# A change to a kernel

A Trainium2 kernel in raw Bass. Each change is traced through the code before it is run; then its result is given, and at the end why.

## The inputs

From the reference program:

~~~python
kernel_name = 'mk_decoder_preln_d4_seqx_r8_a1d446'
~~~

The reference program's inputs, by name, type and shape:

~~~text
x: float32 [8, 256, 128]
ctx_1024: float32 [8, 256, 128]
mask_BxS_ik0: int32 [8, 256]
mask_Bx1xSxS2_ff0: float32 [8, 1, 256, 256]
L0_attn_wq: float32 [128, 128]
L0_attn_wk: float32 [128, 128]
L0_attn_wv: float32 [128, 128]
L0_attn_wo: float32 [128, 128]
L0_attn_norm1_w: float32 [128]
L0_attn_norm2_w: float32 [128]
L0_attn_w1: float32 [512, 128]
L0_attn_w2: float32 [128, 512]
L0_attn_w3: float32 [512, 128]
L0_xattn_Wq: float32 [128, 128]
L0_xattn_bq: float32 [128]
L0_xattn_Wk: float32 [128, 128]
L0_xattn_bk: float32 [128]
L0_xattn_Wv: float32 [128, 128]
L0_xattn_bv: float32 [128]
L0_xattn_Wo: float32 [128, 128]
L0_xattn_bo: float32 [128]
L0_ffn_router_w: float32 [8, 128]
L0_ffn_router_b: float32 [8]
L0_ffn_temperature: float32 [1]
L0_ffn_wg: float32 [8, 128, 256]
L0_ffn_wp: float32 [8, 128, 256]
L0_ffn_wo: float32 [8, 256, 128]
L1_attn_qkv_w: float32 [384, 128]
L1_attn_qkv_b: float32 [384]
L1_attn_proj_w: float32 [128, 128]
L1_attn_proj_b: float32 [128]
L1_xattn_wq: float32 [128, 128]
L1_xattn_wk: float32 [128, 128]
L1_xattn_wv: float32 [128, 128]
L1_xattn_wo: float32 [128, 128]
L1_xattn_bq: float32 [128]
L1_xattn_bk: float32 [128]
L1_xattn_bv: float32 [128]
L1_xattn_bo: float32 [128]
L1_ffn_w_gate: float32 [512, 128]
L1_ffn_w_up: float32 [512, 128]
L1_ffn_w_down: float32 [128, 512]
L2_attn_Wqkv: float32 [384, 128]
L2_attn_bqkv: float32 [384]
L2_attn_gq: float32 [128]
L2_attn_gk: float32 [128]
L2_attn_Wout: float32 [128, 128]
L2_attn_bout: float32 [128]
L2_attn_gout: float32 [128]
L2_xattn_Wq: float32 [128, 1024]
L2_xattn_bq: float32 [1024]
L2_xattn_Wk: float32 [128, 1024]
L2_xattn_bk: float32 [1024]
L2_xattn_Wv: float32 [128, 1024]
L2_xattn_bv: float32 [1024]
L2_xattn_Wo: float32 [1024, 128]
L2_xattn_bo: float32 [128]
L2_ffn_gate_w: float32 [128, 8]
L2_ffn_gate_b: float32 [8]
L2_ffn_w1: float32 [8, 128, 256]
L2_ffn_b1: float32 [8, 256]
L2_ffn_w2: float32 [8, 128, 256]
L2_ffn_b2: float32 [8, 256]
L2_ffn_wg: float32 [8, 256, 256]
L2_ffn_bg: float32 [8, 256]
L2_ffn_w3: float32 [8, 256, 128]
L2_ffn_b3: float32 [8, 128]
L3_attn_qkv_w: float32 [384, 128]
L3_attn_proj_w: float32 [128, 128]
L3_attn_proj_b: float32 [128]
L3_xattn_Wq: float32 [128, 128]
L3_xattn_bq: float32 [128]
L3_xattn_Wk: float32 [128, 128]
L3_xattn_bk: float32 [128]
L3_xattn_Wv: float32 [128, 128]
L3_xattn_bv: float32 [128]
L3_xattn_Wo: float32 [128, 128]
L3_xattn_bo: float32 [128]
L3_ffn_w1: float32 [512, 128]
L3_ffn_b1: float32 [512]
L3_ffn_w2: float32 [128, 512]
L3_ffn_b2: float32 [128]
~~~

## The kernel

This version passes the check below. Parts that the changes do not touch are left out, as marked.

~~~python
import itertools
from contextlib import ExitStack, contextmanager
import numpy as np
import concourse.bass as bass
from concourse import mybir
P = 128
SEQS, SEQ, D = 8, 256, 128
TILES = SEQS * SEQ // P
PT = 4
PAIR = PT * P
PAIRS = TILES // PT
HEADS, HD = 16, 8
GROUPS = 4
Q_PARTS, K_PARTS = (0, 0, 1, 1, 0, 2), (0, 1, 0, 1, 2, 0)
AUG, STRIDE = len(Q_PARTS), 8
# ... lines 16 to 40 left out
class Core:
    def __init__(self, nc, ctx, layout, ks):
# ... lines 43 to 55 left out
        self.ps = ctx.enter_context(nc.psum_tensor("ps", [P, 8, 512], F32))
# ... lines 57 to 59 left out
        self.maxs = sb("maxs", [P, 2, 2, P], BF16)
# ... lines 61 to 126 left out
                setup(v, Link(v, C.sem("vector_step")))
# ... lines 128 to 177 left out
def norm_pair(v, L, C, i, xn, ready):
    moments(v, L, C, [C.xt(i, t) for t in range(PT)])
    rsqrt(v, L, C, C.rstd[:, 0:PT], C.mv[:, 0:PT, 1], LN_EPS)
    for t in range(PT):
        v.tensor_scalar(xn[:, t, :], C.xt(i, t), C.mv[:, t, 0:1], C.rstd[:, t:t + 1],
                        ALU.subtract, ALU.mult).then_inc(ready, 1)
# ... lines 184 to 216 left out
def centre_pair(v, C, m, xn, ready):
    for t in range(PT):
        n = m * PT + t
        v.tensor_scalar(xn[:, t, :], C.x[:, n * D:(n + 1) * D], C.mv[:, n, 0:1], C.rstd[:, n:n + 1],
                        ALU.subtract, ALU.mult).then_inc(ready, 1)
# ... lines 222 to 225 left out
def split_rows(g, L, parts, middle, rest, row):
    L(g.tensor_copy(parts, row))
    L(g.tensor_tensor(rest, row, parts, ALU.subtract))
    L(g.tensor_copy(middle, rest))
    L(g.tensor_tensor(rest, rest, middle, ALU.subtract))
# ... lines 231 to 241 left out
class Place:
    def __init__(self, tau, window, jobs):
        self.tau, self.window, self.jobs = tau, window, jobs
        self.n, self.t = divmod(tau, window)
    def job(self, t, ahead, first=0):
        n, rest = divmod(self.tau - t, self.window)
        return n + ahead if rest == 0 and first <= n + ahead < self.jobs else None
    def early(self, second, t):
        if self.tau == second:
            return 1
        n, rest = divmod(self.tau - t, self.window)
        return n + 2 if rest == 0 and 0 <= n < self.jobs - 2 else None
def attend8(C, k, ks, packed, *, cross, rope=False, causal=False, boundary=None, inner=None):
    nc, w, ps, S = C.nc, C.weights(k), C.ps, C.sem
    kk, V, maxs = C.keys, C.values, C.maxs
    GP, WINDOW = HEADS // 2, HEADS
    SLOTS = PAIRS * WINDOW
# ... lines 259 to 272 left out
    after = (lambda m: min(m, 2) + 1) if rope else (lambda m: (not normed) + (m == PAIRS - 1))
    with ExitStack() as ctx:
# ... lines 275 to 280 left out
        rest = rotc[:, :, 1, :] if rope else sb("rest", [P, 2, PAIR])
        q_parts = sb("q_parts", [P, 2, 3, PAIR], BF16)
        k_parts = sb("k_parts", [P, 2, 3, PAIR], BF16)
        table = sb("table", [P, 1])
        qs = sb("qs", [P, 2, GP, PAIR], BF16)
        qm = sb("qm", [P, 2, SEQ], BF16)
        probs = sb("probs", [P, RING, 2, 2, SEQ])
        pv = sb("pv", [P, 2, SEQ])
        sums = sb("sums", [P, 2, 2, 4])
        att = sb("att", [P, 2 * PT, D])
        attT = sb("attT", [P, PAIR])
        rstd = sb("rstd", [P, 2 * KINDS, TILES]) if rope else None
        scale_of = lambda kind, i: rstd[:, kind, i:i + 1] if rope else C.rstd[:, i:i + 1]
        shift_of = lambda kind, i: rstd[:, KINDS + kind, i:i + 1] if rope else C.shift[:, i:i + 1]
        if masked:
            shape = [P, P] if causal else [P, 2, 2, 2 * SEQ]
            maskT, turnedT = (sb(n, shape, BF16) for n in ("maskT", "turnedT"))
            maskQ = sb("maskQ", [P, SEQ] if causal else shape)
            masked_scores = sb("masked_scores", [P, 2, 2, SEQ], BF16)
        if boundary is not None:
            rowwise, columnwise = boundary
            bnd = sb("bnd", [P, PAIRS, PAIR], I32)
            bndf = sb("bndf", [P, PAIR])
            idx = sb("idx", [P, PAIR])
            bndc = sb("bndc", [P, TILES], I32)
            bndcf = sb("bndcf", [P, TILES])
            upto = sb("upto", [P, P])
            idxc = sb("idxc", [P, TILES])
        half = [slice(64 * j, 64 * j + 64) for j in range(2)]
        kvT = lambda m, a=0, b=PAIR: C.ctxT[:, m * PAIR + a:m * PAIR + b] if cross else hT[:, a:b]
        xp = lambda m: C.x[:, m * PAIR:(m + 1) * PAIR]
        slot = lambda s: (s // WINDOW, s % WINDOW // GP, s % GP)
        parts = lambda m, n, part: (q_parts, k_parts)[n][:, m % 2, part, :]
        def parts_free(eng, m, n):
            if m == 2:
# ... lines 316 to 321 stand in the diff
        def rope_bank(m, n):
            return ROPE_BANKS[0 if m else n]
        def masks_made(eng, m, name):
            if causal:
                eng.wait_ge(S("mask_ready"), 1 if name == "maskT" else 3)
            elif m:
                eng.wait_ge(S("mask_ready"), 8 * m)
            else:
                eng.wait_ge(S(f"first_{name}"), 4)
        def turn_masks(sp, m):
            masks_made(sp, m, "maskT")
            part = lambda one: one[:, :] if causal else one[:, m % 2, :, :]
            sp.dma_start(part(turnedT)[half[0]], part(maskT)[half[1]]).then_inc(S("turned_maskT"), 16)
            sp.dma_start(part(turnedT)[half[1]], part(maskT)[half[0]]).then_inc(S("turned_maskT"), 16)
        def lay_keys(eng, m):
            eng.wait_ge(S("k_parts"), m + 1)
            if m >= 2:
                eng.wait_ge(S("p_ready"), WINDOW * (m - 1))
            for part_slot, part in enumerate(K_PARTS):
                eng.dma_start(kk[part_slot:P:STRIDE, m % 2, :, :], parts(m, 1, part)).then_inc(S("k_laid"), 16)
        def lay_queries(eng, m):
            eng.wait_ge(S("q_parts"), m + 1)
            if m == 1:
                eng.wait_ge(S("rows_cleared"), 32)
            else:
                eng.wait_ge(S("max_in_q"), WINDOW * (m - 1))
            for part_slot, part in enumerate(Q_PARTS):
                eng.dma_start(qs[part_slot:P:STRIDE, m % 2, :, :], parts(m, 0, part)).then_inc(S("q_laid"), 16)
        with C.turn() as block:
            @block.sync
            def _(sp):
                at = ks.index(k)
                if boundary is not None:
                    sp.dma_start(bnd[:, 0, :], rowwise[0:1, 0:PAIR].to_broadcast([P, PAIR]))\
                      .then_inc(S("first_boundary"), 16)
                    sp.dma_start(bndc[:, :], columnwise).then_inc(S("columns_loaded"), 16)
                if at + 1 < len(ks):
                    load_weights(C, sp, ks[at + 1], packed)
                for j in range(2):
                    r = slice(AUG + j, P, STRIDE)
                    sp.dma_start(qs[r, 1, :, :], bcast(C.c("zeros").bitcast(BF16)[r], 1, [P // STRIDE, GP, PAIR]))\
                      .then_inc(S("rows_cleared"), 16)
                if boundary is not None:
                    for m in range(1, PAIRS):
                        sp.dma_start(bnd[:, m, :], rowwise[0:1, m * PAIR:(m + 1) * PAIR].to_broadcast([P, PAIR]))\
                          .then_inc(S("boundary_loaded"), 16)
                if causal:
                    turn_masks(sp, 0)
                for m in range(PAIRS):
                    if m:
                        lay_keys(sp, m)
                    if boundary is not None:
                        turn_masks(sp, m)
                    if m:
                        lay_queries(sp, m)
# ... lines 377 to 385 stand in the diff
                def first(m, n):
                    parts_free(g, m, n)
                    L(g.tensor_copy(parts(m, n, 0), full[:, n, :]))
                def remainder(m, n):
                    if not rope:
                        g.wait_ge(S(("q_full", "k_full")[n]), m + 1)
                    L(g.tensor_tensor(rest[:, n, :], full[:, n, :], parts(m, n, 0), ALU.subtract))
                def second(m, n):
                    if not rope:
                        parts_free(g, m, n)
                    L(g.tensor_copy(parts(m, n, 1), rest[:, n, :]))
                def third(m, n):
                    g.tensor_tensor(parts(m, n, 2), rest[:, n, :], parts(m, n, 1), ALU.subtract)\
                     .then_inc(S(("q_parts", "k_parts")[n]), 1)
                if causal:
                    g.tensor_copy(maskT[:, :], C.c("causalT")).then_inc(S("mask_ready"), 1)
                    g.memset(maskQ[:, 0:P], 0.0).then_inc(S("mask_ready"), 1)
                    g.tensor_scalar(maskQ[:, P:SEQ], C.c("iota"), C.c("position")[:, 0:1], NEG, ALU.is_gt, ALU.mult)\
                     .then_inc(S("mask_ready"), 1)
                if boundary is not None:
                    g.tensor_scalar(upto[:, :], C.c("causalT"), 0.0, None, ALU.is_ge).then_inc(S("columns_ready"), 1)
                    g.wait_ge(S("columns_loaded"), 16)
                    g.tensor_copy(bndcf[:, :], bndc[:, :]).then_inc(S("columns_ready"), 1)
                g.wait_ge(C.weights_loaded[k], 32)
                if rope:
                    g.wait_ge(S("first_full"), 1)
                    first(0, 1)
                remainder(0, 1)
                second(0, 1)
                third(0, 1)
                if boundary is not None:
                    g.wait_ge(S("ranks_ready"), 2)
                    for b in range(2):
                        for kt in range(2):
                            g.tensor_scalar(maskT[:, 0, b, kt * SEQ:(kt + 1) * SEQ], idx[:, b * SEQ:(b + 1) * SEQ],
                                            C.c("position")[:, kt:kt + 1], NEG, ALU.is_lt, ALU.mult)\
                             .then_inc(S("first_maskT"), 1)
                if rope:
                    stages = [(rotate, 3, 16, 1), (first, 3, 16, 1), (remainder, 4, 17, 1), (second, 4, 17, 1),
                              (third, 5, 18, 1), (rotate, 6, 19, 0), (first, 6, 19, 0), (remainder, 7, 20, 0),
                              (second, 7, 20, 0), (third, 8, 21, 0)]
                else:
# ... lines 428 to 437 stand in the diff
                            for kt in range(2):
                                m = p.job(1 + 2 * b + kt, 1, 1)
                                if m is not None:
                                    if b == kt == 0:
# ... lines 442 to 456 stand in the diff
                    if not rope:
# ... lines 458 to 471 stand in the diff
            def _(v):
                L = Link(v, S("vector_step"))
                def norms(a, b):
                    if not rope:
                        yield from norm_steps(v, L, C, a, b, done=S("rstd_ready"))
                        return
                    n = b - a
                    mean, var = C.mv[:, a:b, 0], C.mv[:, a:b, 1]
                    na, nv = (t[:, 0:KINDS * n].rearrange("p (k n) -> p k n", n=n) for t in C.nwt)
                    scale, shift = rstd[:, 0:KINDS, a:b], rstd[:, KINDS:2 * KINDS, a:b]
                    for t in range(a, b):
                        yield L.tick(v.bn_stats(C.stats[:, t, :], C.x[:, t * D:(t + 1) * D]))
                    L.settle()
                    for t in range(a, b):
                        yield L.tick(v.bn_aggr(C.mv[:, t, :], C.stats[:, t, :]))
                    L.settle()
                    yield L.tick(v.tensor_scalar(nv[:, 0, :], var, LN_EPS, None, ALU.add))
                    yield L.tick(v.tensor_scalar(nv[:, 1, :], var, 1.0 + LN_EPS, LN_EPS * LN_EPS, ALU.mult, ALU.add))
                    L.settle()
                    yield L.tick(v.tensor_scalar(scale.bitcast(I32), nv.bitcast(I32), -0.5, 1597463007.0,
                                                 ALU.mult, ALU.add))
                    for _ in range(3):
                        L.settle()
                        yield L.tick(v.scalar_tensor_tensor(na, scale, -0.5, scale, ALU.mult, ALU.mult))
                        L.settle()
                        yield L.tick(v.tensor_tensor(na, na, nv, ALU.mult))
                        L.settle()
                        yield L.tick(v.scalar_tensor_tensor(scale, na, 1.5, scale, ALU.add, ALU.mult))
                    L.settle()
                    yield v.scalar_tensor_tensor(shift, bcast(mean, 1, [P, KINDS, n]), -1.0, scale, ALU.mult, ALU.mult)\
                        .then_inc(S("rstd_ready"), 1)
                def ranks(m):
                    if m:
                        v.wait_ge(S("boundary_loaded"), 16 * (PAIRS - 1))
                        if m == 1:
                            v.wait_ge(S("first_maskT"), 4)
                            v.wait_ge(S("first_maskQ"), 4)
                        else:
                            v.wait_ge(S("mask_ready"), 8 * (m - 1))
                    else:
                        v.wait_ge(S("first_boundary"), 16)
                    yield L.tick(v.tensor_copy(bndf[:, :], bnd[:, m, :]))
                    L.settle()
                    for b in range(2):
                        cols = slice(b * SEQ, (b + 1) * SEQ)
                        yield v.tensor_tensor_scan(idx[:, cols], bndf[:, cols], C.c("zeros"), 0.0, ALU.add, ALU.add)\
                            .then_inc(S("ranks_ready"), 1)
                def first_masks():
                    v.wait_ge(S("ends_ps"), 1)
                    v.tensor_copy(idxc[:, :], ps[:, BANK_M + 1, 0:TILES]).then_inc(S("ends_ready"), 1)
                    v.wait_ge(S("ends_ready"), 1)
                    for b in range(2):
                        for qt in range(2):
                            v.tensor_scalar(maskQ[:, 0, b, qt * SEQ:(qt + 1) * SEQ], w("places"),
                                            idxc[:, 2 * b + qt:2 * b + qt + 1], NEG, ALU.is_gt, ALU.mult)\
                             .then_inc(S("first_maskQ"), 1)
                def values(m):
                    bv = w("bv").rearrange("p (h d) -> p h d", d=HD)
                    v.wait_ge(S("v_proj"), m + 1)
# ... lines 531 to 546 stand in the diff
                            n = (qt + 1) * P if causal else SEQ
                            one = maskQ[:, SEQ - n:SEQ] if causal else maskQ[:, m % 2, b, qt * SEQ:(qt + 1) * SEQ]
                            for j in range(2):
                                ins = v.tensor_tensor_reduce(out=masked_scores[:, j, qt, 0:n],
                                                             in0=ps[:, BANK_M + j, qt * SEQ:qt * SEQ + n], in1=one,
                                                             scale=-1.0, scalar=3.0e38, op0=ALU.add, op1=ALU.min,
                                                             accum_out=nm[:, j, qt:qt + 1])
                        ins.then_inc(S("m_used"), 1)
                    else:
                        v.tensor_reduce(nm, ps[:, BANK_M:BANK_M + 2, :].rearrange("p j (t n) -> p j t n", t=2), AX.X,
                                        ALU.max, negate=True).then_inc(S("m_used"), 1)
                def add_max(s):
                    m, b, gp = slot(s)
                    v.wait_ge(S("maxT_ready"), s + 1)
                    if s >= 2:
                        v.wait_ge(S("p_ready"), s - 1)
                    v.tensor_tensor(qm[:, s % 2, :], qs[:, m % 2, gp, b * SEQ:(b + 1) * SEQ], C.psb(BANK_T)[:, 0:SEQ],
                                    ALU.add).then_inc(S("max_in_q"), 1)
                def turned(n, col):
                    return ps[:, BANK_T, SEQ:2 * SEQ].rearrange("p (t j e) -> p t j e", t=2, e=32)[:, :, :, col]
                def invert(g):
                    v.wait_ge(S("pv_turned"), g + 1)
                    return L.tick(v.reciprocal(sums[:, g % 2, :, :], turned(g, HD)))
                def normalise(g, inverted):
                    m, b, h0 = g // (2 * GROUPS), g // GROUPS % 2, (g % GROUPS) * 4 * HD
                    if m >= 2:
                        v.wait_ge(S("attT_ps"), m - 1)
                    t0 = m % 2 * PT + 2 * b
                    dst = att[:, t0:t0 + 2, h0:h0 + 4 * HD].rearrange("p t (j d) -> p t j d", d=HD)
                    L.upto(inverted)
                    v.tensor_tensor(dst, turned(g, slice(0, HD)), bcast(sums[:, g % 2, :, :], 3, [P, 2, 4, HD]),
                                    ALU.mult).then_inc(S("normalised"), 1)
                def rotate(m, n, a, angles):
                    v.wait_ge(S("qk_proj"), 4 * m + 2 * (1 - n) + a + 1)
                    if m:
# ... lines 582 to 584 left out
                def split_query():
# ... lines 586 to 590 left out
                    L(v.tensor_tensor(rest[:, 0, :], full[:, 0, :], parts(0, 0, 0), ALU.subtract))
                    L(v.tensor_copy(parts(0, 0, 1), rest[:, 0, :]))
                    v.tensor_tensor(parts(0, 0, 2), rest[:, 0, :], parts(0, 0, 1), ALU.subtract)\
# ... lines 594 to 625 left out
                for p in places:
                    s = p.tau
                    if boundary is not None:
                        m = p.job(0, 1, 1)
                        if m is not None:
                            side = ranks(m)
                    if s == (4 if boundary is not None else 0):
                        side = norms(2 * PT if rope else AHEAD, TILES)
                    if s == SLOTS:
                        side = norms_for_next(v, L, C, S("added"), PAIRS - 1, rows=inner, mean_square=rope)
                    for n, t in enumerate(KEYS_AT):
                        if s == t + 1 and t == KEYS_AT[0]:
                            copy_key(GP // 2 + n)
                    if 0 <= s < SLOTS:
                        maximum(s)
                    for n, t in enumerate(KEYS_AT):
                        if s == t + 1 and t != KEYS_AT[0]:
                            copy_key(GP // 2 + n)
                    next(side, None)
                    if 0 <= s - 1 < SLOTS:
                        add_max(s - 1)
                    if rope:
                        for n, a, t, angles in ((1, 0, 1, "cosK"), (1, 1, 2, "sinK"),
                                                (0, 0, 3, "cosK"), (0, 1, 4, "sinK")):
                            m = p.early(t, t + 13)
                            if m is not None:
                                rotate(m, n, a, angles)
                    next(side, None)
                    g, odd = divmod(s - 6, 2)
                    if odd or not 0 <= g < SLOTS // 2:
                        g = None
                    if g is not None:
                        inverted = invert(g)
                    next(side, None)
# ... lines 660 to 669 stand in the diff
                            if m >= 2:
                                v.wait_ge(S("pv_ready"), 2 * GROUPS * (m - 1))
                            values(m)
                    m = p.job(ADD, -1)
                    if m is not None:
                        v.wait_ge(S("out_ready"), m + 1)
                        if rope:
                            v.wait_ge(S("xn_kept"), PT * (m + 1))
                        if inner is not None:
                            v.tensor_tensor(inner[:, m * PAIR:(m + 1) * PAIR],
                                            xn[:, m * PT:(m + 1) * PT, :].rearrange("p t d -> p (t d)"),
                                            ps[:, BANK_B, :], ALU.add).then_inc(S("added"), 1)
                        else:
                            v.wait_ge(S("bo_added"), m + 1)
                            v.tensor_tensor(xp(m), xp(m), ps[:, BANK_B, :], ALU.add).then_inc(S("added"), 1)
                    if p.t == 12 or boundary is not None and p.t == 3 and s < SLOTS:
                        drain(side)
                v.wait_ge(S("added"), PAIRS)
            @block.scalar
            def _(a):
                L = Link(a, S("scalar_step"))
                a.activation(table[:, :], C.c("ones")[:, 0:1], ACT.Exp)
                a.wait_ge(C.weights_loaded[k], 32)
                def exps(s):
                    a.wait_ge(S("p_ready"), s + 1)
                    if s >= RING:
                        a.wait_ge(S("pv_ready"), (s - RING) // 2 + 1)
                    if causal:
                        a.activation(probs[:, s % RING, :, 0, :], ps[:, BANK_P:BANK_P + 2, 0:SEQ], ACT.Exp,
                                     scale=HD ** -0.5)
                        a.activation(probs[:, s % RING, :, 1, P:SEQ], ps[:, BANK_P:BANK_P + 2, SEQ + P:2 * SEQ],
                                     ACT.Exp, scale=HD ** -0.5).then_inc(S("probs_ready"), 1)
                    else:
                        a.activation(probs[:, s % RING, :, :, :].rearrange("p j t n -> p j (t n)"),
# ... lines 704 to 724 left out
                def whole(m, n):
                    a.wait_ge(S(("q_proj", "k_proj")[n]), m + 1)
                    if m:
                        a.wait_ge(S(("q_parts", "k_parts")[n]), m)
                    a.activation(full[:, n, :], ps[:, BANK_A if m or not n else BANK_B, :], ACT.Identity,
                                 bias=w(("bq", "bk")[n]))
# ... lines 731 to 746 left out
                else:
                    for t in range(PT):
                        centre(0, t, 0, xn[:, t, :], "xn_ready")
                    whole(0, 1)
                    first(0, 1)
                    turned_in(0)
                    whole(0, 0)
# ... lines 754 to 758 left out
                for p in places:
                    s = p.tau
# ... lines 761 to 768 left out
                    if 0 <= s - 2 < SLOTS:
                        exps(s - 2)
                    g, odd = divmod(s - 5, 2)
                    if not odd and 0 <= g < SLOTS // 2:
# ... lines 773 to 776 left out
                    if rope:
                        for t in range(PT):
# ... lines 779 to 783 left out
                            m = p.job(2 + t, 1, 2)
                            if m is not None:
                                centre(m, t, 0, xn[:, m * PT + t, :], "xn_kept")
                        m = p.job(VALUES_COPY, 1, 1)
# ... lines 788 to 791 left out
                    else:
# ... lines 793 to 801 left out
                        for n, second_pair, t in ((1, 1, 10), (0, 5, 20)):
                            m = p.early(second_pair, t)
                            if m is not None:
                                whole(m, n)
# ... lines 806 to 808 left out
                    m = p.job(ATT_COPY, -1)
# ... lines 810 to 813 left out
            def _(pe):
# ... lines 815 to 822 left out
                              skip_group_check=True).then_inc(S("ends_ps"), 1)
                def write_mask(bank, m, b, mask, turned):
                    for out, own in ((0, True), (1, False), (1, True), (0, False)):
                        j = out if own else 1 - out
                        one = (mask if own else turned)[half[j]]
                        dst = ps[half[out], bank + j, :]
                        if causal:
                            dst = dst.rearrange("p (c n) -> p c n", n=P)[:, 0:4:3, :]
                            one = bcast(one, 1, [64, 2, P])
                        else:
                            one = one[:, m % 2, b, :]
                        pe.matmul(dst, C.identb[half[j], half[j]], one, start=True, stop=False, skip_group_check=True)
                def max_scores(s):
                    m, b, gp = slot(s)
                    if s < GP:
                        pe.wait_ge(S("q_ready"), gp + 1)
                        key_copied(pe, gp)
                    if s == 0:
                        pe.wait_ge(S("v_ready"), 1)
                        if rope:
                            pe.wait_ge(S("rotated"), 4)
                    if s % WINDOW == 0:
                        if m:
                            pe.wait_ge(S("k_laid"), 96 * m)
                            pe.wait_ge(S("q_laid"), 96 * m)
                        if boundary is not None and s == 0:
                            pe.wait_ge(S("ends_ready"), 1)
                    if s:
                        pe.wait_ge(S("m_used"), s)
                    for qt in range(2):
                        q0, c = b * SEQ + qt * P, qt * SEQ
                        n = (qt + 1) * P if causal else SEQ
                        for j in range(2):
                            mm = pe.matmul(ps[:, BANK_M + j, c:c + n], qs[half[j], m % 2, gp, q0:q0 + P],
                                           kk[half[j], m % 2, gp, b * SEQ:b * SEQ + n], start=True, stop=True)
                    mm.then_inc(S("m_ready"), 1)
                def turn_max(s):
                    pe.wait_ge(S("maxs_ready"), s + 1)
                    for qt in range(2):
                        mm = pe.transpose(C.psb(BANK_T)[:, qt * P:(qt + 1) * P], maxs[:, s % 2, qt, :], C.identb[:, :])
                    mm.then_inc(S("maxT_ready"), 1)
                def prob_scores(s):
                    m, b, gp = slot(s)
                    pe.wait_ge(S("max_in_q"), s + 1)
                    if s:
                        pe.wait_ge(S("probs_ready"), s)
                    if s % WINDOW == 0 and (boundary is not None or causal and s == 0):
                        masks_made(pe, m, "maskT")
                        pe.wait_ge(S("turned_maskT"), 32 * (m + 1))
                    if masked:
                        write_mask(BANK_P, m, b, maskT, turnedT)
                    for kt in range(2):
                        k0, c = b * SEQ + kt * P, kt * SEQ
                        for c0, c1 in ([(0, SEQ)] if not causal else [(0, P), (P, SEQ)][kt:]):
                            for j in range(2):
                                mm = pe.matmul(ps[:, BANK_P + j, c + c0:c + c1], kk[half[j], m % 2, gp, k0:k0 + P],
                                               qm[half[j], s % 2, c0:c1],
                                               start=not masked, stop=True, skip_group_check=True)
                    mm.then_inc(S("p_ready"), 1)
                def weigh_values(g, kt):
                    m, b = g // (2 * GROUPS), g // GROUPS % 2
                    if kt == 0:
                        pe.wait_ge(S("probs_ready"), 2 * g + 2)
                        if g % (2 * GROUPS) == 0:
                            pe.wait_ge(S("v_ready"), m + 1)
                        if g:
                            pe.wait_ge(S("pv_copied"), g)
                    q0 = P if causal and kt else 0
                    for j in range(4):
                        mm = pe.matmul(ps[32 * j:32 * j + 32, BANK_V, q0:SEQ],
                                       V[:, m % 2 * PT + 2 * b + kt, (g % GROUPS) * 4 + j, :],
                                       probs[:, (2 * g + j // 2) % RING, j % 2, kt, q0:SEQ],
                                       start=kt == 0, stop=kt == 1, skip_group_check=causal,
                                       tile_position=(0, 32 * j))
                    if kt == 1:
                        mm.then_inc(S("pv_ready"), 1)
                def turn_values(s, g):
                    pe.wait_ge(S("maxs_ready"), min(s, SLOTS))
                    if s > SLOTS:
                        pe.wait_ge(S("max_in_q"), SLOTS)
                        pe.wait_ge(S("normalised"), g)
                    pe.wait_ge(S("pv_copied"), g + 1)
                    for t in range(2):
                        mm = pe.transpose(ps[:, BANK_T, SEQ + t * P:SEQ + (t + 1) * P], pv[:, g % 2, t * P:(t + 1) * P],
                                          C.ident)
                    mm.then_inc(S("pv_turned"), 1)
                def place_key(gp):
                    bank = KEY_BANKS[gp]
                    if gp == 0:
                        pe.wait_ge(S("k_parts"), 1)
                    if bank == FIRST_V:
                        pe.wait_ge(S("v_ready"), 1)
                    if bank in KEY_BANKS[:gp]:
                        key_copied(pe, gp - 1 - KEY_BANKS[:gp][::-1].index(bank))
                    for part in range(3):
                        mm = pe.matmul(ps[:, bank, :], C.lay[:, 1, part, gp, :], parts(0, 1, part), start=part == 0,
                                       stop=part == 2)
                    mm.then_inc(S("keys_placed"), 1)
                def place_query(gp):
                    bank = QUERY_BANKS[gp]
                    if gp == 0:
                        pe.wait_ge(S("q_parts"), 1)
                        pe.wait_ge(S("hT_ready"), 2) if rope else pe.wait_ge(S("q_full"), 1)
                    elif bank in KEY_BANKS:
                        key_copied(pe, KEY_BANKS.index(bank))
                    elif rope:
                        pe.wait_ge(S("rotated"), 2)
                    else:
                        pe.wait_ge(S("k_full"), 1)
                    if bank in QUERY_BANKS[:gp]:
                        pe.wait_ge(S("q_ready"), gp - QUERY_BANKS[:gp][::-1].index(bank))
                    for part in range(3):
                        mm = pe.matmul(ps[:, bank, :], C.lay[:, 0, part, gp, :], parts(0, 0, part),
                                       start=part == 0, stop=part == 2)
                    mm.then_inc(S("queries_placed"), 1)
                def project(m, bank, wt, src, done):
                    pe.matmul(ps[:, bank, :], w(wt), src, start=True, stop=True).then_inc(S(done), 1)
# ... lines 940 to 957 left out
                def beside(p):
                    for i in range(PT):
                        m = p.job(VALUES[i], 1, 1)
# ... lines 961 to 1018 left out
                    for i in range(2):
                        m = p.job(ATT[i], -1)
                        if m is None:
                            continue
                        if i == 0:
                            pe.wait_ge(S("normalised"), 2 * GROUPS * (m + 1))
# ... lines 1025 to 1030 left out
                    for t in range(PT):
                        m = p.job(OUT[t], -1)
# ... lines 1033 to 1059 left out
                for p in places:
                    s = p.tau
                    side = beside(p)
                    g, odd = divmod(s - 6, 2)
                    if not odd and 0 <= g < SLOTS // 2:
                        turn_values(s, g)
                    if 0 <= s - 1 < SLOTS:
# ... lines 1067 to 1070 left out
                    if 0 <= g < SLOTS // 2:
# ... lines 1072 to 1074 left out
                    if 0 <= s + 1 < SLOTS:
                        max_scores(s + 1)
                    if 0 <= s - 1 < SLOTS:
# ... lines 1078 to 1088 left out
    nc, w, ps = C.nc, C.weights(k), C.ps
# ... lines 1090 to 1103 left out
                L = Link(v, C.sem("vector_step"))
# ... lines 1105 to 1201 left out
class Sorting:
    def __init__(self, C, name, nth, experts, sb):
# ... lines 1204 to 1209 left out
        self.before = sb("before", [P, P])
# ... lines 1211 to 1216 left out
        self.rows_of = sb("rows_of", [P, SLICES], I32)
# ... lines 1218 to 1240 left out
    def constants(self, g):
# ... lines 1242 to 1245 left out
        g.tensor_tensor(self.spread[:, :, :], bcast(first, 1, [P, E, E]), bcast(first, 2, [P, E, E]), ALU.subtract)\
         .then_inc(ready, 1)
        g.wait_ge(ready, 3)
        g.tensor_tensor(self.before_b[:, :], self.before[:, :], C.ident, ALU.subtract).then_inc(ready, 1)
        g.tensor_scalar(self.lower[:, :, :], self.spread[:, :, :], 0.0, 1.0, ALU.max, ALU.min).then_inc(ready, 1)
    def ranks(self, pe, bank):
        S, n, ps = self.C.sem, TILES * 8, self.C.ps
# ... lines 1253 to 1260 left out
    def places(self, v, L, bank, table_bank):
        C, S, E, G = self.C, self.C.sem, 8, 2 * TILES
        n, W, ps = TILES * E, HALVES * SLICES, self.C.ps
# ... lines 1264 to 1298 left out
        v.tensor_scalar(self.rows_of[:, :], self.owner[:, 1, :], C.c("position")[:, 0:1], None, ALU.add)\
# ... lines 1300 to 1306 left out
        C, S = self.C, self.C.sem
# ... lines 1308 to 1311 left out
        S, G, W, ps = self.C.sem, 2 * TILES, HALVES * SLICES, self.C.ps
# ... lines 1313 to 1321 left out
        C, S = self.C, self.C.sem
# ... lines 1323 to 1332 left out
    def weights(self, sp, j):
        row = sp.value_load(self.rows_of[0:1, j:j + 1], min_val=0, max_val=7 * P)
# ... lines 1335 to 1337 left out
        C, S = self.C, self.C.sem
# ... lines 1339 to 1348 left out
        C, S = self.C, self.C.sem
# ... lines 1350 to 1356 left out
        C, S = self.C, self.C.sem
# ... lines 1358 to 1361 left out
def norm_all(v, L, C, xn, normed):
    def even(a, b):
        for n in range(a, b, 2):
            v.tensor_scalar(xn[:, n, :], C.x[:, n * D:(n + 1) * D], C.mv[:, n, 0:1], C.rstd[:, n:n + 1],
                            ALU.subtract, ALU.mult).then_inc(C.sem("xn_even"), 1)
# ... lines 1367 to 1390 left out
    S = C.sem
# ... lines 1392 to 1451 left out
                L = Link(v, C.sem("vector_step"))
                for t in range(TILES):
                    self.add(v, L, t)
def sinkhorn_moe(C, k, ks, packed):
    nc, w, ps = C.nc, C.weights(k), C.ps
    E, FT, ROUNDS, N = 8, 2, 3, SLICE
    LOGITS, RANKS, TABLE = 7, 6, 5
    with ExitStack() as ctx:
# ... lines 1460 to 1478 left out
        with C.turn() as block:
# ... lines 1480 to 1497 left out
            def _(v):
# ... lines 1499 to 1510 left out
                for r in range(ROUNDS):
# ... lines 1512 to 1515 left out
                    v.tensor_tensor(la[:, :, :], la[:, :, :], bcast(mx, 2, [P, TILES, E]), ALU.subtract)\
# ... lines 1517 to 1520 left out
                    v.tensor_tensor(packed_la[:, :, :].rearrange("p t (b e) -> p b t e", e=E), la4,
                                    bcast(st[:, 3, :].rearrange("p (b t) -> p b t", t=2), 3, [P, SEQS, 2, E]),
                                    ALU.subtract).then_inc(S("rows_done"), 1)
# ... lines 1524 to 1528 left out
                    L(v.tensor_tensor(stT[:, 3:4], stT[:, 0:1], stT[:, 2:3], ALU.subtract))
# ... lines 1530 to 1637 left out
def top2_moe(C, k, ks, packed):
    nc, w, ps = C.nc, C.weights(k), C.ps
    E, FT, N = 8, 2, SLICE
    LOGITS, RANKS, TABLE = 7, 6, 5
    with ExitStack() as ctx:
# ... lines 1643 to 1655 left out
        with C.turn() as block:
# ... lines 1657 to 1667 left out
            def _(v):
# ... lines 1669 to 1676 left out
                v.tensor_tensor(gap[:, 0, :], top[:, 1, :], top[:, 0, :], ALU.subtract).then_inc(S("gap_ready"), 1)
# ... lines 1678 to 1780 left out
    nc, w, ps = C.nc, C.weights(k), C.ps
# ... lines 1782 to 1832 left out
                L = Link(v, C.sem("vector_step"))
# ... lines 1834 to 2031 left out
    nc, w, ps = C.nc, C.weights(k), C.ps
# ... lines 2033 to 2078 left out
                L = Link(v, C.sem("vector_step"))
# ... lines 2080 to 2288 left out
def block_attention(C, k, ks, packed):
    nc, w, ps = C.nc, C.weights(k), C.ps
# ... lines 2291 to 2293 left out
    with ExitStack() as ctx:
# ... lines 2295 to 2317 left out
        with C.turn() as block:
# ... lines 2319 to 2329 left out
            def _(v):
                L = Link(v, C.sem("vector_step"))
# ... lines 2332 to 2343 left out
                def pair(m):
# ... lines 2345 to 2358 left out
                    v.tensor_tensor(heads4(shifted[:, r, :, :]), q, bcast(mx[:, r, :, :], 3, [P, PT, HEADS, HD]),
                                    ALU.subtract).then_inc(S("shifted"), 1)
# ... lines 2361 to 2476 left out
    nc, w, ps = C.nc, C.weights(k), C.ps
# ... lines 2478 to 2512 left out
                L = Link(v, C.sem("vector_step"))
# ... lines 2514 to 2677 left out
def int8_ffn(C, k, ks, packed, out):
    nc, w, ps = C.nc, C.weights(k), C.ps
# ... lines 2680 to 2682 left out
    with ExitStack() as ctx:
# ... lines 2684 to 2709 left out
        with C.turn() as block:
            S = C.sem
            @block.vector
            def _(v):
                L = Link(v, S("vector_step"))
                def whole_max(n, src):
                    v.tensor_reduce(rowmax[:, n:n + 1], src, AX.X, ALU.max).then_inc(S("row_max"), 1)
# ... lines 2717 to 2731 left out
                for n in range(HALF):
                    v.tensor_scalar(xn[:, n, :], C.x[:, n * D:(n + 1) * D], C.mv[:, n, 0:1], C.rstd[:, n:n + 1],
                                    ALU.subtract, ALU.mult).then_inc(S("xn_low"), 1)
# ... lines 2735 to 2749 left out
                whole_max(0, xmax[:, :])
# ... lines 2751 to 2759 left out
                whole_max(1, hmax[:, :])
# ... lines 2761 to 2873 left out
def wide_attention(C, k, ks, packed, maskd):
    nc, w, S, ps = C.nc, C.weights(k), C.sem, C.ps
    DK, M = 64, 8
    SLOTS = SEQS * M
# ... lines 2878 to 2881 left out
    with ExitStack() as ctx:
# ... lines 2883 to 2890 left out
        V = sb("v", [P, 2, 2, M * P])
# ... lines 2892 to 2894 left out
        nm = sb("nm", [P, 2, 4])
# ... lines 2896 to 2902 left out
        places = [Place(tau, M, SEQS) for tau in range(-2 * M, SLOTS + 2 * M)]
        def projected(tau):
            n, t = divmod(tau, M)
            m = n + (t >= QK)
            return (m if 0 <= m < SEQS else None), (t - QK) % M
        with C.turn() as block:
# ... lines 2909 to 2927 left out
            def _(v):
                L = Link(v, S("vector_step"))
                def masked(s, j):
                    for qt in range(2):
                        v.tensor_tensor_reduce(out=sc[:, s % 2, j, qt, :], in0=ps[:, BANK_S + j, qt * SEQ:(qt + 1) * SEQ],
                                               in1=mask[:, s // M % 2, qt, :], scale=1.0, scalar=-3.0e38, op0=ALU.add,
                                               op1=ALU.max, accum_out=mx[:, s % 2, 2 * j + qt:2 * j + qt + 1])\
# ... lines 2935 to 2937 left out
                for p in places:
                    s = p.tau
                    m = p.job(4, 2, first_own)
                    if m is not None:
                        side = norm_steps(v, L, C, 2 * m, 2 * m + 2, done=S("rstd_ready"))
                    if s == SLOTS:
                        side = norms_for_next(v, L, C, S("added"), AHEAD // 2)
                    live = 0 <= s < SLOTS
# ... lines 2946 to 2953 left out
                    if 0 <= s - 2 < SLOTS:
# ... lines 2955 to 2958 left out
                    if live:
                        v.wait_ge(S("scores_used"), 4 * (s + 1))
                        v.tensor_scalar(nm[:, s % 2, :], mx[:, s % 2, :], -1.0, None, ALU.mult).then_inc(S("masked"), 1)
                    if 0 <= s - 1 < SLOTS:
# ... lines 2963 to 2967 left out
                        for j in range(2):
                            for qt in range(2):
                                one = pr[:, r % 3, j, qt, :]
                                v.tensor_scalar(one, one, inv[:, r % 2, 2 * j + qt:2 * j + qt + 1], None, ALU.mult)\
                                 .then_inc(S("normalised"), 1)
# ... lines 2973 to 2979 left out
                    for n in range(4):
                        m = p.job(n + 2, 1, 1)
# ... lines 2982 to 2988 left out
                    m = p.job(0, -2)
# ... lines 2990 to 2993 left out
                    if p.t == 5 and s < SLOTS:
# ... lines 2995 to 2998 left out
            def _(a):
# ... lines 3000 to 3002 left out
                for p in places:
                    s = p.tau
                    if 0 <= s - 3 < SLOTS:
# ... lines 3006 to 3011 left out
                    m = p.job(6, 1)
# ... lines 3013 to 3015 left out
                    m, u = projected(p.tau - 1)
# ... lines 3017 to 3022 left out
                    if 0 <= s - 2 < SLOTS:
# ... lines 3024 to 3026 left out
                    if 0 <= s < SLOTS:
                        a.wait_ge(S("masked"), s + 1)
                        for j in range(2):
                            for qt in range(2):
                                n = 2 * j + qt
                                ins = a.activation(pr[:, s % 3, j, qt, :], sc[:, s % 2, j, qt, :], ACT.Exp,
                                                   bias=nm[:, s % 2, n:n + 1], accum_out=sums[:, s % 2, n:n + 1])
                        ins.then_inc(S("exp_done"), 1)
                    m = p.job(6, 2)
# ... lines 3036 to 3045 left out
            def _(pe):
                pe.wait_ge(C.context_loaded, 16)
                pe.wait_ge(C.weights_loaded[k], 32)
                def scores(s):
# ... lines 3050 to 3053 left out
                    for qt in range(2):
                        for j in range(2):
                            mm = pe.matmul(ps[:, BANK_S + j, qt * SEQ:(qt + 1) * SEQ],
                                           q[half[j], u % 4, qt * P:(qt + 1) * P], kk[half[j], u % 4, :],
                                           start=True, stop=True)
                    mm.then_inc(S("scores_ready"), 1)
                def turn(s):
# ... lines 3061 to 3065 left out
                    for j in range(2):
                        pe.wait_ge(S("normalised"), 4 * s + 2 * j + 2)
                        for kt in range(2):
                            for qt in range(2):
                                mm = pe.transpose(ps[:, BANK_T + j, kt * SEQ + qt * P:kt * SEQ + (qt + 1) * P],
                                                  pr[:, s % 3, j, qt, kt * P:(kt + 1) * P], C.ident)
# ... lines 3072 to 3086 left out
                def beside(p):
                    m, u = projected(p.tau)
# ... lines 3089 to 3096 left out
                    if 0 <= p.tau + 2 < 4:
                        n = p.tau + 2
# ... lines 3099 to 3101 left out
                    for n in range(4):
                        m = p.job(n + 1, 1, 1)
# ... lines 3104 to 3113 left out
                    m = p.job(5, 1)
# ... lines 3115 to 3121 left out
                    for t in range(2):
                        m = p.job(6 + t, -1)
# ... lines 3124 to 3134 left out
                for p in places:
                    s = p.tau
                    side = beside(p)
                    if 0 <= s - 2 < SLOTS:
                        turn(s - 2)
                    next(side, None)
                    if 0 <= s + 1 < SLOTS:
                        scores(s + 1)
                    next(side, None)
                    if 0 <= s - 2 < SLOTS:
# ... lines 3145 to 3147 left out
def decoder(nc, xd, ctxTd, boundary, maskd, packed, layout, out, normed, expert_out, ks):
    with ExitStack() as ctx:
# ... lines 3150 to 3155 left out
        with C.turn() as block:
# ... lines 3157 to 3164 left out
            def _(g):
                L = Link(g, C.sem("pool_step"))
                g.memset(C.lay[:, 1, :, :, :], 0.0).then_inc(C.sem("lay_cleared"), 1)
                L.tick(g.memset(C.maxs[:], 0.0))
# ... lines 3169 to 3173 left out
                L = Link(v, C.sem("vector_step"))
# ... lines 3175 to 3235 left out
def constants():
# ... lines 3237 to 3251 left out
    aug[:, AUG:AUG + 2] = 1.0
# ... lines 3253 to 3347 left out
~~~

## The check

Each version is built for the chip and then run in the instruction-level simulator with its race detector on. The run must end, and the outputs must be finite and agree with the reference within bounds. A version can fail by a data race, a semaphore race, a deadlock, NaN or inf, wrong values, a read of memory that it has not written, or a refusal by the build. The simulator fills memory that was never written with NaN and refuses most reads of bytes that still belong to an earlier tile.

## Change 1, to the kernel above

~~~diff
--- before.py
+++ after.py
@@ -316,6 +316,11 @@
                 eng.wait_ge(S(("queries_placed", "keys_placed")[n]), GP)
             elif m > 2:
                 eng.wait_ge(S(("q_laid", "k_laid")[n]), 96 * (m - 2))
+        def max_rows(s):
+            return maxs[:, s % 2, :, :].rearrange("p t (j r) -> p j t r", j=2)
+        def whole_max(s):
+            return maxs[:, s % 2, :, :].rearrange("p t r -> p (t r)").bitcast(F32)\
+                .rearrange("p (t j r) -> p j t r", t=2, j=2)[:, :, :, AUG // 2]
         def key_copied(eng, gp):
             eng.wait_ge(S("later_keys" if gp >= GP // 2 else "early_keys"), gp % (GP // 2) + 1)
         places = [Place(tau, WINDOW, PAIRS) for tau in range(-WINDOW, SLOTS + 14)]
@@ -377,9 +382,10 @@
             @block.gpsimd
             def _(g):
                 L = Link(g, S("pool_step"))
-                def beside_maximum(p):
-                    if 0 < p.tau <= SLOTS:
-                        g.wait_ge(S("maxs_ready"), p.tau)
+                def low_part(s):
+                    g.wait_ge(S("m_used"), s + 1)
+                    g.tensor_tensor(max_rows(s)[:, :, :, AUG], whole_max(s), max_rows(s)[:, :, :, AUG + 1],
+                                    ALU.subtract).then_inc(S("maxs_ready"), 1)
                 def rotate(m, n):
                     g.wait_ge(S("rotated"), 4 * m + (4, 2)[n])
                     L(g.tensor_tensor(full[:, n, :], rotc[:, n, 0, :], rotc[:, n, 1, :], ALU.add))
@@ -428,10 +434,11 @@
                     stages = [(remainder, 3, 12, 1), (second, 4, 13, 1), (third, 5, 14, 1),
                               (remainder, 7, 22, 0), (second, 8, 23, 0), (third, 9, 24, 0)]
                 for p in places:
+                    if 0 <= p.tau < SLOTS:
+                        low_part(p.tau)
                     for stage, second_pair, t, n in stages:
                         m = p.early(second_pair, t)
                         if m is not None:
-                            beside_maximum(p)
                             stage(m, n)
                     if boundary is not None:
                         for b in range(2):
@@ -442,15 +449,13 @@
                                         g.wait_ge(S("ranks_ready"), 2 * (m + 1))
                                         if m >= 2:
                                             g.wait_ge(S("p_ready"), WINDOW * (m - 1))
-                                    beside_maximum(p)
                                     g.tensor_scalar(maskT[:, m % 2, b, kt * SEQ:(kt + 1) * SEQ],
                                                     idx[:, b * SEQ:(b + 1) * SEQ], C.c("position")[:, kt:kt + 1], NEG,
                                                     ALU.is_lt, ALU.mult).then_inc(S("mask_ready"), 1)
                             for qt in range(2):
-                                m = p.job(2 + 2 * b + qt, 1, 1)
+                                m = p.job((5, 9, 10, 11)[2 * b + qt], 1, 1)
                                 if m is not None:
                                     n = (m * 2 + b) * 2 + qt
-                                    beside_maximum(p)
                                     g.tensor_scalar(maskQ[:, m % 2, b, qt * SEQ:(qt + 1) * SEQ], w("places"),
                                                     idxc[:, n:n + 1], NEG, ALU.is_gt, ALU.mult)\
                                      .then_inc(S("mask_ready"), 1)
@@ -458,14 +463,12 @@
                         m = p.job(3, 0)
                         if m is not None:
                             g.wait_ge(S("xn_ready"), PT * (m + 1))
-                            beside_maximum(p)
                             x3 = xp(m).rearrange("p (t d) -> p t d", d=D)
                             g.tensor_tensor(x3, x3, bcast(w("bo"), 1, [P, PT, D]), ALU.add).then_inc(S("bo_added"), 1)
                     else:
                         m = p.job(ADD + 1, -1)
                         if m is not None:
                             g.wait_ge(S("added"), m + 1)
-                            beside_maximum(p)
                             L.tick(g.tensor_tensor(xp(m), xp(m), inner[:, m * PAIR:(m + 1) * PAIR], ALU.add))
                 L.settle()
             @block.vector
@@ -531,16 +534,11 @@
                     v.tensor_tensor(V[:, m % 2 * PT:(m % 2 + 1) * PT, :, 0:HD],
                                     ps[:, BANK_B if m else FIRST_V, :].rearrange("p (t h d) -> p t h d", t=PT, d=HD),
                                     bcast(bv, 1, [P, PT, HEADS, HD]), ALU.add).then_inc(S("v_ready"), 1)
-                def rows_of(s):
-                    return maxs[:, s % 2, :, :].rearrange("p t (j r) -> p j t r", j=2)
-                def whole(s):
-                    return maxs[:, s % 2, :, :].rearrange("p t r -> p (t r)").bitcast(F32)\
-                        .rearrange("p (t j r) -> p j t r", t=2, j=2)[:, :, :, AUG // 2]
                 def maximum(s):
                     if masked and s % WINDOW == 0:
                         masks_made(v, s // WINDOW, "maskQ")
                     v.wait_ge(S("m_ready"), s + 1)
-                    nm = whole(s)
+                    nm = whole_max(s)
                     if masked:
                         m, b, gp = slot(s)
                         for qt in range(2):
@@ -660,10 +658,6 @@
                     if g is not None:
                         normalise(g, inverted)
                     next(side, None)
-                    if 0 <= s < SLOTS:
-                        v.wait_ge(S("m_used"), s + 1)
-                        v.tensor_tensor(rows_of(s)[:, :, :, AUG], whole(s), rows_of(s)[:, :, :, AUG + 1],
-                                        ALU.subtract).then_inc(S("maxs_ready"), 1)
                     if not rope:
                         m = p.job(VALUES_COPY, 1, 1)
                         if m is not None:
~~~

### Trace

1. Hunks in order.
- After `parts_free`: adds `max_rows(s)` and `whole_max(s)`, views of `maxs[:, s % 2]` (SBUF).
- gpsimd: `beside_maximum` (a wait on `maxs_ready`) goes; `low_part(s)` arrives: wait `m_used >= s+1`, subtract inside `maxs`, increment `maxs_ready`.
- gpsimd loop: `low_part(p.tau)` is called first in every slot; the `beside_maximum` calls go.
- `maskQ` jobs move from t = 2,3,4,5 to t = 5,9,10,11; `mask_ready` counts are unchanged.
- `bo_added` and rope add: only the `beside_maximum` calls go.
- vector `maximum`: uses `whole_max`; the local views go.
- vector loop: the subtraction after `normalise`, with its `v.wait_ge(S("m_used"), s + 1)`, goes.

2. Operands of `low_part`. `maxs` is BF16 `[P,2,2,P]`. `max_rows` splits 128 into j=2, r=64; index AUG=6 gives shape `[P,2,2]`. `whole_max` views 128 bf16 as 64 fp32, j=2, r=32, index 3, which covers bf16 elements 6 and 7. Inputs and output are all SBUF, so the ban on GpSimd touching PSUM is not met. Element 6 is overwritten in place after the element that contains it is read, element by element, as in the removed vector form. Legal.

3. Who writes element 6/7 before the read? `maximum(s)` writes `nm = whole_max(s)` and increments `m_used`. In the masked case four `tensor_tensor_reduce` run and only the last one increments. VectorE is described as strict FIFO, and PE's `pe.wait_ge(S("m_used"), s)` already uses that one increment to cover all four reads of BANK_M. The low part is ordered behind `m_used >= s+1`. Closed.

4. Reuse of the `maxs` slot. Does `maximum(s+2)` overwrite bytes still in use for s? On vector, `add_max(s)` in slot s+1 comes earlier and waits `maxT_ready >= s+1`. That follows `turn_max(s)`, which waits `maxs_ready >= s+1`, that is `low_part(s)`. Closed.

5. `masked_scores` lost the vector's own `m_used` wait. Are the writes of s and s+1 ordered? `maximum(s+1)` waits `m_ready >= s+2`. `max_scores(s+1)` increments it after `pe.wait_ge(S("m_used"), s+1)`. Ordered through PE.

6. Deadlock: gpsimd is now on the critical path, so no wait in its slot T may need a later low part.
- Boundary, m=1, T=1: `ranks_ready >= 4`. Vector sets `side = ranks(1)` in slot 0; it has three yields and slot 0 prints four `next(side, None)`. Met in slot 0.
- Middle, m=2, T=17: `p_ready >= 16` needs `prob_scores(15)`, whose chain needs only `low_part(15)`. Met.
- Non-rope stages: `remainder` at 3, 7, 12, 22 waits on scalar `first` at 2, 6, 11, 21. One slot of margin.
- Rope: `rotate` at 3 and 16 follows vector rotations at 1,2 and 14,15; n=0 at 6 and 19 follows 3,4 and 16,17.
- `ADD + 1` follows vector's ADD by one slot.
- Last slots: for tau >= SLOTS no low part is issued and none is waited for beyond SLOTS.
No cycle appears.

7. Mask timing. For m=1 the eight increments end at T=11, and `masks_made` asks for 8 at s=16. For m=2 they end at T=27, before s=32. `ranks(2)` at slot 16 asks for 8, already reached. Is `maskQ[:, m % 2]` free for m=2? `p_ready >= 16` was awaited at T=17, before T=21, so the maxima of pair 0 are done. `idxc` is written before `ranks(1)` signals. Closed.

8. What else did `maxs_ready` carry? Before, vector slot s ran `maximum(s)`, `add_max(s-1)`, rotations, `invert(g)`, `normalise(g)`, then the subtraction that incremented `maxs_ready`. Hence `maxs_ready >= s+1` also meant that `invert` and `normalise` of slot s had finished. Both read `ps[:, BANK_T, SEQ:2 * SEQ]` through `turned`. Now gpsimd increments it straight after `m_used`, which comes at the start of vector slot s.

9. `turn_values(s, g)` against vector. It waits `maxs_ready >= s`, now only `maximum(s-1)` plus the low part. The previous `normalise(g-1)` lies in slot s-2, before `maximum(s-1)` on vector, so it is covered. `add_max(s-2)` lies after `maximum(s-1)` and is no longer covered by that wait, but `prob_scores(s-2)` in PE slot s-1 waited `max_in_q >= s-1`. Closed.

10. `turn_max(s)` against vector, s=6. Vector slot 6 has g=0: `maximum(6)` (m_used 7), `add_max(5)` (max_in_q 6), `invert(0)`, `normalise(0)`. PE slot 6 has `turn_values(6,0)`, `turn_max(5)`, `max_scores(7)` waiting `m_used >= 7`, and `prob_scores(5)` waiting `max_in_q >= 6`. PE slot 7: s-6 is odd, so there is no `turn_values`; then comes `turn_max(6)`, which waits only `maxs_ready >= 7`. gpsimd supplies that after `m_used >= 7`. Everything PE waits for is raised by `add_max(5)` or earlier, while `invert(0)` and `normalise(0)` come after `add_max(5)` on vector.

11. Is there another edge from `normalise(0)` to `turn_max(6)`? The printed waits on `normalised` are in `turn_values` for s > SLOTS and in the ATT job at the end of a pair, where the count is `2 * GROUPS * (m + 1)`. Neither stands between them. PE lines 1067 to 1070 are left out; the printed body of `turn_max` has one wait. `attT_ps` orders only pairs. No printed line supplies the edge.

12. Does it matter when columns differ? `turn_max` writes `C.psb(BANK_T)[:, 0:SEQ]` and `normalise` reads the other half, on all partitions of the same bank. The Trainium skill's PSUM page says a TensorE write and a VectorE read in one bank and quadrant at once collide even at disjoint columns, and that guarding is by bank. The kernel itself guards this: `turn_values` past SLOTS waits `max_in_q` although `add_max` reads other columns. So the pair is an unordered bank conflict. It recurs for every even s from 6 to SLOTS-1.

13. Weighing. Addresses, `maxs` reuse, mask counts and deadlock close. The open fault is BANK_T: `turn_max(s)` on PE beside `invert`/`normalise` of slot s on vector, with the ordering lost when `maxs_ready` moved off vector. The four matmuls of `prob_scores(s-1)` may separate them in time, but nothing orders them. The forecast is that the race detector reports a PSUM bank conflict first, in the first attention's slot 6.

Verdict before the run: it fails with a data race (chance of passing: 17 in 100).

### Result

The version failed with a data race.

~~~text
PsumBankConflict: PSUM bank conflict (core 0): PE WRITE(ps) and the earlier DVE READ(ps) both use PSUM bank 4, partitions 0-31, and nothing orders them: the earlier instruction is DVE instruction #160 and engine PE is only synchronized with DVE instructions through #156.
Prior Instruction I-595 : DVE TensorTensor wait:S[vector_step]>=71 out=[dt.float32@L0_attn_att_set:[[1024, 128], [128, 2], [1, 32]]] in=[dt.float32@ps_set+2304:[[4096, 128], [32, 8], [1, 8]], dt.float32@L0_attn_sums_set:[[16, 128], [1, 8], [0, 8]]] op=AluOpType.mult  update:S[normalised]++1
Current Instruction I-2017 :  PE Matmult wait:S[maxs_ready]>=7 out=[dt.bfloat16@ps_set+4096:[[8192, 128], [1, 128]]] in=[dt.bfloat16@identb_set:[[128, 128], [1, 128]], dt.bfloat16@maxs_set:[[512, 128], [1, 128]]] start_tensor_calc=True stop_tensor_calc=True is_transpose=True tile_size=(128, 128) tile_position=(0, 0) 
~~~

## Trying a fix

Step 10 found this fault: DVE #160 is `normalise(0)` reading bank 4; `turn_max(6)` on PE waits `maxs_ready` >= 7, reaching only DVE #156. PE needs `normalised` >= (s - 6) // 2 + 1, that is `s // 2 - 2`, before each transpose from s = 6.

~~~diff
--- before.py
+++ after.py
@@ -853,4 +853,6 @@
                 def turn_max(s):
                     pe.wait_ge(S("maxs_ready"), s + 1)
+                    if s >= 6:
+                        pe.wait_ge(S("normalised"), s // 2 - 2)
                     for qt in range(2):
                         mm = pe.transpose(C.psb(BANK_T)[:, qt * P:(qt + 1) * P], maxs[:, s % 2, qt, :], C.identb[:, :])
~~~

For s = 6 and 7 the count is 1, for s = 63 it is 29, so every normalisation through vector slot s is covered, and `invert` with it. Its `turn_values` precedes `turn_max(s)` on PE, and the old position of `maxs_ready` carried the same edge, so no deadlock is expected. The low part stays on gpsimd. The remaining risk is a key copy or rotation, or a left-out PE line before `max_scores`, that relied on the old `maxs_ready`. Chance of passing: 80 in 100.

The patched version passed the check.

The pass confirms that the added `normalised` edge closes the conflict, though not on a chip, where the patched version was not run. It cures the fault and keeps the subtraction on gpsimd; from s = 6 on, even s lose the overlap of `turn_max(s)` with `invert` and `normalise`. At odd s the wait asks for nothing new. The cause's "reaching only DVE #156" misattributes: `maxs_ready` reaches `maximum(6)`, while #156 is likely `add_max(5)`, which PE awaits through `max_in_q`.

## Why change 1 failed

The deciding rule is the one on the Trainium skill's PSUM page: a TensorE write and a VectorE read that meet in one bank and quadrant collide even at disjoint columns. It gives error 1004 and mostly wrong read data, so a chip would be harmed whenever the two overlap (not run). Before the change, queue order on vector protected these lines, because the subtraction that raised the count came after `normalise`.

The trace in hindsight. The forecast was right. Steps 8, 10 and 12 hold and decided it. Step 10 places `turn_max(5)` in PE slot 6 and `turn_max(6)` in slot 7, a call order that stands in left-out lines, as step 11 partly admits. The failing run settles step 11's doubt about those lines: no edge to the read existed. Step 13's count of four matmuls in `prob_scores` is exact only without a mask: with one, `write_mask` adds four, and the causal form has six score matmuls. The pass of the patched version bears out steps 4 to 7 as far as the check reaches: no second fault stood behind the first.

To carry over. When the instruction that raises a semaphore moves to another engine, list what preceded it on the old queue, and check that every consumer on another engine that touches the same bytes as those instructions, or the same PSUM bank and quadrant even at disjoint columns, is still ordered after them.
